# First full version of the pre-activation directional convolution: five hand-synchronised engine programs with split float32r matmuls, a depthwise conv shared between TensorE and VectorE, and a two-image software-pipelined loop

A Trainium2 kernel in raw Bass, reviewed for correctness before it was run.

## The reference

~~~python
import numpy as np
import jax
import jax.numpy as jnp
def _softmax(x, axis=-1):
    return jax.nn.softmax(x, axis=axis)
def _gelu(x):
    return jax.nn.gelu(x, approximate=True)
def _silu(x):
    return jax.nn.silu(x)
def _sigmoid(x):
    return jax.nn.sigmoid(x)
def _layernorm(x, axis=-1, eps=1e-5):
    m = jnp.mean(x, axis=axis, keepdims=True)
    v = jnp.var(x, axis=axis, keepdims=True)
    return (x - m) / jnp.sqrt(v + eps)
def _scatter_add(tgt, idx, src, axis=0):
    return tgt.at[idx].add(src)
def _segment_sum(src, seg, n):
    return jax.ops.segment_sum(src, seg, n)
kernel_name = 'mk_conv_preact_d1_conv_nchw256_efd0a5'
def setup_inputs(seed: int = 0):
    np.random.seed(seed)
    _w = jnp.asarray
    def _rec_inputs():
        import jax
        import jax.numpy as jnp
        _gk = jax.random.key(seed)
        x = -0.0003957 + 1 * jax.random.normal(jax.random.fold_in(_gk, 1), (16, 256, 56, 56), jnp.float32)
        return x
    x = _rec_inputs()
    def _L0_conv_setup():
        import jax, jax.numpy as jnp
        import numpy as np
        OFFSETS8 = ((0, 1), (0, -1), (1, 0), (-1, 0), (1, 1), (1, -1), (-1, 1), (-1, -1))
        DIRS = 8
        key = jax.random.key(seed)
        k1, k2, k3, k4 = jax.random.split(key, 4)
        B, C, H, W = (16, 256, 56, 56)
        x = jax.random.normal(k1, (B, C, H, W), dtype=jnp.float32)
        dw_weight = jax.random.normal(k2, (C, 1, 3, 3), dtype=jnp.float32) * 0.1
        pw_weight = jax.random.normal(k3, (DIRS * C, C), dtype=jnp.float32) * 0.05
        pw_bias = jax.random.normal(k4, (DIRS * C,), dtype=jnp.float32) * 0.01
        return {'x': x, 'dw_weight': dw_weight, 'pw_weight': pw_weight, 'pw_bias': pw_bias}
    _L0_conv_all = _L0_conv_setup()
    _L0_conv_in = {k: v for k, v in _L0_conv_all.items() if k in ('dw_weight', 'pw_weight', 'pw_bias', )}
    del _L0_conv_all
    return {
        "x": x,
        "L0_conv_dw_weight": _L0_conv_in["dw_weight"],
        "L0_conv_pw_weight": _L0_conv_in["pw_weight"],
        "L0_conv_pw_bias": _L0_conv_in["pw_bias"],
    }
def reference(x, L0_conv_dw_weight, L0_conv_pw_weight, L0_conv_pw_bias):
    import jax
    import jax.numpy as jnp
    def _L0_conv_ref(x, dw_weight, pw_weight, pw_bias):
        import jax, jax.numpy as jnp
        import numpy as np
        OFFSETS8 = ((0, 1), (0, -1), (1, 0), (-1, 0), (1, 1), (1, -1), (-1, 1), (-1, -1))
        DIRS = 8
        B, C, H, W = x.shape
        h = jax.lax.conv_general_dilated(x, dw_weight, window_strides=(1, 1), padding=((1, 1), (1, 1)), dimension_numbers=('NCHW', 'OIHW', 'NCHW'), feature_group_count=C)
        h = jax.nn.gelu(h, approximate=False)
        maps = jnp.einsum('bchw,oc->bohw', h, pw_weight) + pw_bias[None, :, None, None]
        maps = maps.reshape(B, DIRS, C, H, W)
        out = jnp.zeros_like(x)
        for i, (dx, dy) in enumerate(OFFSETS8):
            diff = jnp.roll(x, shift=(dy, dx), axis=(-2, -1)) - x
            out = out + maps[:, i] * diff
        return out
    def _gn(v, G=32, eps=1e-5):
        B_, C_, H_, W_ = v.shape
        g = v.reshape(B_, G, C_ // G, H_, W_)
        m = jnp.mean(g, axis=(2, 3, 4), keepdims=True)
        s = jnp.var(g, axis=(2, 3, 4), keepdims=True)
        return ((g - m) / jnp.sqrt(s + eps)).reshape(v.shape)
    def _ln_c(v, eps=1e-6):
        m = jnp.mean(v, axis=1, keepdims=True)
        s = jnp.var(v, axis=1, keepdims=True)
        return (v - m) / jnp.sqrt(s + eps)
    def _ln_t(v, eps=1e-5):
        m = jnp.mean(v, axis=-1, keepdims=True)
        s = jnp.var(v, axis=-1, keepdims=True)
        return (v - m) / jnp.sqrt(s + eps)
    def _to_tokens(v):
        B_, C_, H_, W_ = v.shape
        return v.reshape(B_, C_, H_ * W_).transpose(0, 2, 1)
    def _from_tokens(t, like):
        B_, C_, H_, W_ = like.shape
        return t.transpose(0, 2, 1).reshape(B_, C_, H_, W_)
    x = x + _L0_conv_ref(_gn(x), L0_conv_dw_weight, L0_conv_pw_weight, L0_conv_pw_bias)
    return x
_drawn_inputs = setup_inputs
def setup_inputs(seed=0):
    import zlib
    import numpy as np
    out = dict(_drawn_inputs(seed))
    spreads = {}
    factors = {}
    for name, (base, spread) in spreads.items():
        noise = np.random.default_rng([zlib.crc32(name.encode()), seed]).standard_normal(out[name].shape)
        drawn = base * np.exp(spread * noise) if base else spread * noise
        out[name] = jnp.asarray(drawn.astype(out[name].dtype))
    for name, factor in factors.items():
        out[name] = (out[name] * factor).astype(out[name].dtype)
    return out
~~~

## The kernel

A first version; none has passed the check yet.

The kernel computes group norm, a 3x3 depthwise conv, an exact gelu, a 256-to-2048 pointwise matmul and a sum of eight direction maps times wrapped neighbour differences, then adds the input. Each step handles eight image rows, and a loop body handles two images, so buffer parities stay fixed across trips. Matmul operands are split into float32r high and low parts for near-fp32 accuracy. Opposite directions share one difference plane, and the norm scale is folded into the map bias step so that differences use raw x.

~~~python
import concourse.bass as bass
from concourse import mybir
from contextlib import ExitStack
def preact_directional_conv(nc, x, pw_t, pw_b, dw, out):
    F32, F32R = mybir.dt.float32, mybir.dt.float32r
    ALU, ACT, AX = mybir.AluOpType, mybir.ActivationFunctionType, mybir.AxisListType
    P = 128
    B, C, H, W = x.shape
    HALVES = C // P
    DIRS = 8
    ROWS = 8
    TILES = H // ROWS
    PX = ROWS * W
    HP, WP = H + 2, W + 2
    TR = ROWS + 2
    PLANE = HP * WP
    GROUP = 8
    EPS = 1e-5
    STEPS = 2 * TILES
    BODIES = B // 2
    BANK = 512
    E3 = (ROWS + 1) * WP
    E1 = ROWS * WP
    PAIRS = ((0, 1, 1, WP), (2, 3, 3, 1), (4, 7, 0, WP + 1), (6, 5, 2, WP - 1))
    NP = len(PAIRS)
    TAPS_PE = ((0, 1, 2, 3), (0, 1, 2, 3))
    TAPS_DVE = tuple(tuple(t for t in range(9) if t not in pe) for pe in TAPS_PE)
    ND = max(len(t) for t in TAPS_PE)
    def taps_before(n, g):
        return n * (len(TAPS_DVE[0]) + len(TAPS_DVE[1])) + sum(len(t) for t in TAPS_DVE[:g])
    PAIRS_BODY = STEPS * HALVES * NP
    GROUPS = [q % 3 for q in range(PAIRS_BODY - 1)] + [1]
    def last_user(q):
        p = q - 1
        while GROUPS[p % PAIRS_BODY] != GROUPS[q]:
            p -= 1
        return p
    x_src = x.rearrange("b (g p) h w -> b g p h w", p=P)
    out_dst = out.rearrange("b (g p) h w -> b p g (h w)", p=P)
    ctx = ExitStack()
    with ctx:
        def sb(name, shape, dt=F32):
            return ctx.enter_context(nc.sbuf_tensor(name, shape, dt))
        def sem(name):
            return ctx.enter_context(nc.semaphore(name))
        def window(base, dims):
            return bass.AP(base.tensor, base.offset, [list(base.ap[0])] + [list(d) for d in dims])
        GUARD = 2
        xpad_t = [sb(f"xpad{i}", [P, GUARD + HALVES * PLANE]) for i in range(2)]
        xpad = [t[:, GUARD:].rearrange("p (g r c) -> p g r c", g=HALVES, c=WP) for t in xpad_t]
        xn = [sb(f"xn{i}", [P, HALVES, TR, WP]) for i in range(2)]
        xhi = [sb(f"xhi{i}", [P, HALVES, TR, WP], F32R) for i in range(2)]
        xlo = [sb(f"xlo{i}", [P, HALVES, TR, WP], F32R) for i in range(2)]
        hid = [sb(f"hid{i}", [P, HALVES, PX]) for i in range(2)]
        hhi = [sb(f"hhi{i}", [P, HALVES, PX], F32R) for i in range(2)]
        hlo = [sb(f"hlo{i}", [P, HALVES, PX], F32R) for i in range(2)]
        ediff = [sb(f"ediff{i}", [P, 3 * E3 + E1]) for i in range(2)]
        acc = [sb(f"acc{i}", [P, 2, PX]) for i in range(2)]
        outb = [sb(f"outb{i}", [P, HALVES, PX]) for i in range(2)]
        w_raw = xpad_t[1][:, 0:HALVES * DIRS * C].rearrange("p (k m) -> p k m", k=HALVES)
        w_hi = sb("w_hi", [P, HALVES, DIRS * C], F32R)
        w_lo = sb("w_lo", [P, HALVES, DIRS * C], F32R)
        dw_f = sb("dw_f", [P, HALVES, 9])
        dw_hi = sb("dw_hi", [P, HALVES, 9], F32R)
        dw_lo = sb("dw_lo", [P, HALVES, 9])
        diag_hi = sb("diag_hi", [P, HALVES, ND, P], F32R)
        diag_lo = sb("diag_lo", [P, HALVES, ND, P], F32R)
        ident = sb("ident", [P, P])
        pb_f = sb("pb_f", [P, HALVES, DIRS])
        zeros = sb("zeros", [P, HALVES, 1, WP])
        neg_half = sb("neg_half", [P, HALVES])
        bn = sb("bn", [P, HALVES, TILES, 6])
        moments = sb("moments", [P, 32])
        mom_t = sb("mom_t", [P, 32])
        sums = sb("sums", [P, 4])
        mean_t = sb("mean_t", [P, 32])
        dev_t = sb("dev_t", [P, 32])
        devs_t = sb("devs_t", [P, 32])
        mean_b = sb("mean_b", [P, 32])
        devs_b = sb("devs_b", [P, 32])
        var_eps = sb("var_eps", [P, HALVES])
        neg_mean = sb("neg_mean", [P, HALVES])
        rstd = [sb(f"rstd{i}", [P, HALVES]) for i in range(2)]
        shift = [sb(f"shift{i}", [P, HALVES]) for i in range(2)]
        bias = [sb(f"bias{i}", [P, HALVES, DIRS]) for i in range(2)]
        psum = ctx.enter_context(nc.psum_tensor("psum", [P, 8, BANK], F32))
        def conv_bank(g):
            return psum[:, g, 0:PX]
        def maps(q):
            b = 2 + 2 * GROUPS[q % PAIRS_BODY]
            return psum[:, b:b + 2, 0:PX]
        weights_in = sem("weights_in")
        x_in = [sem(f"x_in{i}") for i in range(2)]
        out_sent = [sem(f"out_sent{i}") for i in range(2)]
        consts = sem("consts")
        split = sem("split")
        stat = sem("stat")
        scales = sem("scales")
        wraps = sem("wraps")
        xn_s = sem("xn_s")
        xhi_s = sem("xhi_s")
        xlo_s = sem("xlo_s")
        conv_s = sem("conv_s")
        tap_s = sem("tap_s")
        gelu_s = sem("gelu_s")
        hhi_s = sem("hhi_s")
        hlo_s = sem("hlo_s")
        ediff_s = sem("ediff_s")
        maps_s = sem("maps_s")
        biased_s = sem("biased_s")
        prod_s = sem("prod_s")
        acc_s = sem("acc_s")
        fold_s = sem("fold_s")
        final_s = sem("final_s")
        PROD0, ACC0, FINAL0 = NP, NP - 1, HALVES
        STAT = HALVES * TILES + 13
        CONSTS_FIRST, CONSTS = 5, 8
        block = ctx.enter_context(nc.Block())
        def loop(engine, body):
            with engine.Fori(0, BODIES - 1) as i:
                body(i * STEPS, i * 2, False)
            body((BODIES - 1) * STEPS, (BODIES - 1) * 2, True)
        @block.sync
        def _(sp):
            def load_image(b, par):
                for g in range(HALVES):
                    sp.dma_start(xpad[par][:, g, 1:H + 1, 1:W + 1], x_src[b, g]).then_inc(x_in[par], 16)
            load_image(0, 0)
            sp.dma_start(dw_f[:], dw.rearrange("(g p) t -> p g t", p=P)).then_inc(weights_in, 16)
            sp.dma_start(pb_f[:], pw_b).then_inc(weights_in, 16)
            sp.dma_start(w_raw, pw_t.rearrange("(k p) m -> p k m", p=P)).then_inc(weights_in, 16)
            sp.wait_ge(split, 2)
            def body(n0, b0, last):
                for nl in range(STEPS):
                    t, par = nl % TILES, (nl // TILES) % 2
                    if t == 0 and not (last and nl):
                        sp.wait_ge(final_s, n0 * 2 + nl * 2 + FINAL0)
                        load_image(b0 + par + 1, 1 - par)
                    sp.wait_ge(final_s, n0 * 2 + (nl * 2 + 2 + FINAL0))
                    sp.dma_start(out_dst[b0 + par, :, :, t * PX:(t + 1) * PX],
                                 outb[nl % 2][:]).then_inc(out_sent[nl % 2], 16)
            loop(sp, body)
            for par in range(2):
                sp.wait_ge(out_sent[par], 16 * B * TILES // 2)
        @block.gpsimd
        def _(pool):
            nc.gpsimd.memset(ident[:], 0.0).then_inc(consts, 1)
            pool.wait_ge(consts, 1)
            nc.gpsimd.affine_select(out=ident[:], in_=ident[:], compare_op=ALU.not_equal, fill=1.0, base=0,
                                    pattern=[[-1, P]], channel_multiplier=1).then_inc(consts, 1)
            nc.gpsimd.memset(neg_half[:], -0.5).then_inc(consts, 1)
            nc.gpsimd.memset(zeros[:], 0.0).then_inc(consts, 1)
            nc.gpsimd.memset(moments[:], 0.0).then_inc(consts, 1)
            nc.gpsimd.memset(xpad_t[0][:, 0:GUARD], 0.0).then_inc(consts, 1)
            for par in range(2):
                nc.gpsimd.memset(xn[par][:], 0.0).then_inc(consts, 1)
            pool.wait_ge(split, 2)
            nc.gpsimd.memset(xpad_t[1][:, 0:GUARD], 0.0).then_inc(consts, 1)
            pool.sem_inc(final_s, FINAL0)
            def norm_scales(j, par):
                pool.wait_ge(stat, j * STAT + STAT)
                nc.gpsimd.tensor_tensor(rstd[par][:], var_eps[:], neg_half[:], ALU.pow).then_inc(scales, 1)
                pool.wait_ge(scales, j * 3 + 1)
                nc.gpsimd.tensor_tensor(shift[par][:], neg_mean[:], rstd[par][:], ALU.mult).then_inc(scales, 1)
                nc.gpsimd.tensor_tensor(bias[par][:], pb_f[:], window(rstd[par][:], [[1, HALVES], [0, DIRS]]),
                                        ALU.mult).then_inc(scales, 1)
            def split_x(n, nl):
                par = nl % 2
                pool.wait_ge(xhi_s, n + 1)
                nc.gpsimd.tensor_tensor(xlo[par][:], xn[par][:], xhi[par][:].bitcast(F32),
                                        ALU.subtract).then_inc(xlo_s, 1)
            def split_h(n, nl):
                par = nl % 2
                pool.wait_ge(hhi_s, n + 1)
                nc.gpsimd.tensor_tensor(hlo[par][:], hid[par][:], hhi[par][:].bitcast(F32),
                                        ALU.subtract).then_inc(hlo_s, 1)
            def differences(n, nl, b, g):
                t, par = nl % TILES, (nl // TILES) % 2
                top = GUARD + g * PLANE + t * ROWS * WP
                above = xpad_t[par][:, top - 1:top]
                center = xpad_t[par][:, top + WP:top + WP + 1]
                left = xpad_t[par][:, top + WP - 1:top + WP]
                if t == 0 and g == 0:
                    pool.wait_ge(wraps, b * 4 + 4)
                pool.wait_ge(prod_s, n * 2 * NP + (g * NP - NP + PROD0))
                nc.gpsimd.tensor_tensor(
                    window(ediff[g][:, 0:1], [[E3, 3], [1, E3]]), window(above, [[1, 3], [1, E3]]),
                    window(center, [[0, 3], [1, E3]]), ALU.subtract).then_inc(ediff_s, 1)
                nc.gpsimd.tensor_tensor(
                    ediff[g][:, 3 * E3:], window(left, [[1, E1]]), window(center, [[1, E1]]),
                    ALU.subtract).then_inc(ediff_s, 1)
            def finish(n, nl, g):
                t, par = nl % TILES, (nl // TILES) % 2
                if g == 0:
                    pool.wait_ge(out_sent[nl % 2], (n - nl) * 8 + 16 * (nl // 2))
                pool.wait_ge(acc_s, n * 2 * (NP - 1) + (g + 1) * (NP - 1) + ACC0)
                o = outb[nl % 2][:, g, :]
                nc.gpsimd.tensor_tensor(o, acc[g][:, 0, :], acc[g][:, 1, :], ALU.subtract).then_inc(fold_s, 1)
                pool.wait_ge(fold_s, n * 2 + g + 1)
                o = o.rearrange("p (r c) -> p r c", c=W)
                nc.gpsimd.tensor_tensor(o, o, xpad[par][:, g, t * ROWS + 1:(t + 1) * ROWS + 1, 1:W + 1],
                                        ALU.add).then_inc(final_s, 1)
            norm_scales(0, 0)
            split_x(0, 0)
            split_x(1, 1)
            differences(0, 0, 0, 0)
            split_h(0, 0)
            split_x(2, 2)
            def body(n0, b0, last):
                for nl in range(STEPS):
                    t, par, n = nl % TILES, nl // TILES, n0 + nl
                    for g in range(HALVES):
                        if g == 0:
                            differences(n, nl, b0 + par, 1)
                            if not (last and nl + 1 >= STEPS):
                                split_h(n + 1, nl + 1)
                        else:
                            if not (last and nl + 1 >= STEPS):
                                differences(n + 1, nl + 1, b0 + (nl + 1) // TILES, 0)
                            if not (last and nl + 3 >= STEPS):
                                split_x(n + 3, nl + 3)
                            if t == 3 and not (last and par):
                                norm_scales(b0 + par + 1, 1 - par)
                        finish(n, nl, g)
            loop(pool, body)
        @block.scalar
        def _(act):
            def wrap(b, par):
                act.wait_ge(x_in[par], (b - par) * 16 + 32)
                v = xpad[par]
                nc.scalar.copy(v[:, :, 1:H + 1, 0:1], v[:, :, 1:H + 1, W:W + 1]).then_inc(wraps, 1)
                nc.scalar.copy(v[:, :, 1:H + 1, W + 1:WP], v[:, :, 1:H + 1, 1:2]).then_inc(wraps, 1)
                act.wait_ge(wraps, b * 4 + 2)
                nc.scalar.copy(v[:, :, 0:1, :], v[:, :, H:H + 1, :]).then_inc(wraps, 1)
                nc.scalar.copy(v[:, :, H + 1:HP, :], v[:, :, 1:2, :]).then_inc(wraps, 1)
            def normalise(nl, b):
                t, par, ip = nl % TILES, nl % 2, (nl // TILES) % 2
                r0, r1 = (1 if t == 0 else 0), (TR - 1 if t == TILES - 1 else TR)
                if t == 0:
                    nc.scalar.copy(xn[par][:, :, 0:1, :], zeros[:]).then_inc(xn_s, 1)
                    act.wait_ge(scales, b * 3 + 3)
                if t == TILES - 1:
                    nc.scalar.copy(xn[par][:, :, TR - 1:TR, :], zeros[:]).then_inc(xn_s, 1)
                for g in range(HALVES):
                    nc.scalar.activation(
                        xn[par][:, g, r0:r1, 1:W + 1], xpad[ip][:, g, t * ROWS + r0:t * ROWS + r1, 1:W + 1],
                        ACT.Identity, bias=shift[ip][:, g:g + 1], scale=rstd[ip][:, g:g + 1]).then_inc(xn_s, 1)
            def split_x_hi(nl, b):
                t, par = nl % TILES, nl % 2
                act.wait_ge(xn_s, b * (2 * TILES + 2) + (2 * (t + 1) + 1 + (t == TILES - 1)))
                nc.scalar.copy(xhi[par][:], xn[par][:]).then_inc(xhi_s, 1)
            def gelu(n, nl, g):
                act.wait_ge(tap_s, taps_before(n, g + 1))
                nc.scalar.activation(hid[nl % 2][:, g, :], conv_bank(g), ACT.Gelu).then_inc(gelu_s, 1)
            def split_h_hi(n, nl):
                act.wait_ge(gelu_s, n * 2 + 2)
                nc.scalar.copy(hhi[nl % 2][:], hid[nl % 2][:]).then_inc(hhi_s, 1)
            def add_bias(n0, q, k):
                ip, g = (q // (2 * NP * TILES)) % 2, (q // NP) % 2
                for side in range(2):
                    d = PAIRS[k][side]
                    act.wait_ge(maps_s, n0 * (4 * NP) + (2 * q + side + 1))
                    m = maps(q)[:, side, :]
                    nc.scalar.activation(m, m, ACT.Identity, bias=bias[ip][:, g, d:d + 1],
                                         scale=rstd[ip][:, g:g + 1]).then_inc(biased_s, 1)
            wrap(0, 0)
            act.wait_ge(consts, CONSTS)
            normalise(0, 0)
            split_x_hi(0, 0)
            normalise(1, 0)
            split_x_hi(1, 0)
            gelu(0, 0, 0)
            gelu(0, 0, 1)
            split_h_hi(0, 0)
            normalise(2, 0)
            split_x_hi(2, 0)
            gelu(1, 1, 0)
            def body(n0, b0, last):
                for nl in range(STEPS):
                    t, par, n = nl % TILES, nl // TILES, n0 + nl
                    more = lambda k: not (last and nl + k >= STEPS)
                    b3 = b0 + (nl + 3) // TILES
                    q = nl * 2 * NP
                    add_bias(n0, q, 0)
                    if more(1):
                        gelu(n + 1, nl + 1, 1)
                    add_bias(n0, q + 1, 1)
                    if more(1):
                        split_h_hi(n + 1, nl + 1)
                    add_bias(n0, q + 2, 2)
                    if more(3):
                        normalise(nl + 3, b3)
                    add_bias(n0, q + 3, 3)
                    if more(3):
                        split_x_hi(nl + 3, b3)
                    add_bias(n0, q + 4, 0)
                    if more(2):
                        gelu(n + 2, nl + 2, 0)
                    add_bias(n0, q + 5, 1)
                    if t == 2 and not (last and par):
                        wrap(b0 + par + 1, 1 - par)
                    add_bias(n0, q + 6, 2)
                    add_bias(n0, q + 7, 3)
            loop(act, body)
        @block.vector
        def _(dve):
            def image_stats(b, par, first, count):
                for c in range(first, first + count):
                    g, t = divmod(c, TILES)
                    if c == 0:
                        dve.wait_ge(x_in[par], (b - par) * 16 + 32)
                    nc.vector.bn_stats(bn[:, g, t, :], xpad[par][:, g, 1 + t * ROWS:1 + (t + 1) * ROWS, 1:W + 1]
                                       ).then_inc(stat, 1)
            def group_stats(b):
                done = [HALVES * TILES]
                def then(ins):
                    ins.then_inc(stat, 1)
                    done[0] += 1
                def wait():
                    dve.wait_ge(stat, b * STAT + done[0])
                by8 = lambda v: v.rearrange("p (a e) -> p a e", e=GROUP)
                wide = lambda v: window(v, [[1, 32 // GROUP], [0, GROUP]])
                wait()
                for g in range(HALVES):
                    then(nc.vector.bn_aggr(moments[:, 2 * g:2 * g + 2], bn[:, g, :, :].rearrange("p t s -> p (t s)")))
                wait()
                then(nc.vector.transpose(mom_t[:], moments[:]))
                wait()
                then(nc.vector.reduce_sum(sums[:], by8(mom_t[:]), axis=AX.X))
                wait()
                then(nc.vector.tensor_scalar(by8(mean_t[:]), wide(sums[:]), 1.0 / GROUP, None, ALU.mult))
                wait()
                then(nc.vector.tensor_tensor(dev_t[:], mom_t[:], mean_t[:], ALU.subtract))
                wait()
                then(nc.vector.tensor_tensor(dev_t[:], dev_t[:], dev_t[:], ALU.mult))
                wait()
                then(nc.vector.reduce_sum(sums[:], by8(dev_t[:]), axis=AX.X))
                wait()
                then(nc.vector.tensor_scalar(by8(devs_t[:]), wide(sums[:]), 1.0 / GROUP, None, ALU.mult))
                wait()
                then(nc.vector.transpose(mean_b[:], mean_t[:]))
                then(nc.vector.transpose(devs_b[:], devs_t[:]))
                wait()
                then(nc.vector.scalar_tensor_tensor(var_eps[:], mean_b[:, 1:4:2], EPS, devs_b[:, 0:3:2],
                                                    ALU.add, ALU.add))
                then(nc.vector.tensor_scalar(neg_mean[:], mean_b[:, 0:3:2], -1.0, None, ALU.mult))
            def multiply(n0, q, k):
                m, g = q // NP, (q // NP) % 2
                if k == 0:
                    dve.wait_ge(ediff_s, n0 * 4 + (2 * m + 2))
                    dve.wait_ge(final_s, n0 * 2 + (m - 1 + FINAL0))
                dve.wait_ge(biased_s, n0 * (4 * NP) + (2 * q + 2))
                _, _, e, step = PAIRS[k]
                diff = window(ediff[g][:, e * E3 + 1:e * E3 + 2], [[step, 2], [WP, ROWS], [1, W]])
                a = maps(q).rearrange("p s (r c) -> p s r c", c=W)
                to = acc[g][:].rearrange("p s (r c) -> p s r c", c=W) if k == 0 else a
                nc.vector.tensor_tensor(to, a, diff, ALU.mult).then_inc(prod_s, 1)
            def accumulate(n0, q, k):
                m, g = q // NP, (q // NP) % 2
                dve.wait_ge(prod_s, n0 * (2 * NP) + (q + 1 + PROD0))
                if k > 1:
                    dve.wait_ge(acc_s, n0 * 2 * (NP - 1) + (m * (NP - 1) + k - 1 + ACC0))
                nc.vector.tensor_tensor(acc[g][:], maps(q), acc[g][:], ALU.add).then_inc(acc_s, 1)
            def tap(n, nl, g, j):
                if j >= len(TAPS_DVE[g]):
                    return
                ky, kx = divmod(TAPS_DVE[g][j], 3)
                if j == 0:
                    dve.wait_ge(conv_s, n * 2 + (g + 1))
                else:
                    dve.wait_ge(tap_s, taps_before(n, g) + j)
                bank = conv_bank(g).rearrange("p (r c) -> p r c", c=W)
                nc.vector.scalar_tensor_tensor(
                    bank, xn[nl % 2][:, g, ky:ky + ROWS, kx:kx + W], dw_f[:, g, TAPS_DVE[g][j]:TAPS_DVE[g][j] + 1],
                    bank, ALU.mult, ALU.add).then_inc(tap_s, 1)
            dve.wait_ge(consts, CONSTS_FIRST)
            image_stats(0, 0, 0, HALVES * TILES)
            group_stats(0)
            dve.wait_ge(weights_in, 48)
            nc.vector.tensor_copy(w_hi[:], w_raw).then_inc(split, 1)
            dve.wait_ge(split, 1)
            nc.vector.tensor_tensor(w_lo[:], w_raw, w_hi[:].bitcast(F32), ALU.subtract).then_inc(split, 1)
            nc.vector.tensor_copy(dw_hi[:], dw_f[:]).then_inc(split, 1)
            dve.wait_ge(split, 3)
            nc.vector.tensor_tensor(dw_lo[:], dw_f[:], dw_hi[:].bitcast(F32), ALU.subtract).then_inc(split, 1)
            dve.wait_ge(split, 4)
            for g in range(HALVES):
                for j, t in enumerate(TAPS_PE[g]):
                    for diag, w in ((diag_hi, dw_hi[:].bitcast(F32)), (diag_lo, dw_lo[:])):
                        nc.vector.tensor_scalar(diag[:, g, j, :], ident[:], w[:, g, t:t + 1], None,
                                                ALU.mult).then_inc(split, 1)
            dve.sem_inc(prod_s, PROD0)
            dve.sem_inc(acc_s, ACC0)
            for n in range(2):
                for g in range(HALVES):
                    for j in range(9):
                        tap(n, n, g, j)
            MEASURE = {(1, 1): 3, (2, 0): 4, (2, 1): 4, (3, 0): 3}
            def body(n0, b0, last):
                for nl in range(STEPS):
                    t, par, n = nl % TILES, nl // TILES, n0 + nl
                    first = 0
                    for g in range(HALVES):
                        q = (nl * 2 + g) * NP
                        taps = not (last and nl + 2 >= STEPS)
                        def beside(j):
                            if taps:
                                tap(n + 2, nl + 2, g, j)
                        measure = MEASURE.get((t, g), 0) if not (last and par) else 0
                        done = sum(v for k, v in MEASURE.items() if k < (t, g))
                        multiply(n0, q, 0)
                        if measure:
                            image_stats(b0 + par + 1, 1 - par, done, measure)
                        multiply(n0, q + 1, 1)
                        beside(0)
                        accumulate(n0, q + 1, 1)
                        beside(1)
                        multiply(n0, q + 2, 2)
                        beside(2)
                        accumulate(n0, q + 2, 2)
                        beside(3)
                        multiply(n0, q + 3, 3)
                        beside(4)
                        accumulate(n0, q + 3, 3)
                        for j in range(5, 9):
                            beside(j)
                        if (t, g) == (3, 0) and not (last and par):
                            group_stats(b0 + par + 1)
            loop(dve, body)
        @block.tensor
        def _(pe):
            def conv(n, nl, g):
                par, bank = nl % 2, conv_bank(g)
                pe.wait_ge(xhi_s, n + 1)
                if not (isinstance(n, int) and n == 0):
                    pe.wait_ge(gelu_s, n * 2 + (g - 1))
                def products(diag, xs, start, stop):
                    for j, t in enumerate(TAPS_PE[g]):
                        ky, kx = divmod(t, 3)
                        last = nc.tensor.matmul(bank, diag[:, g, j, :], xs[par][:, g, ky:ky + ROWS, kx:kx + W],
                                                start=start and j == 0, stop=stop and j == len(TAPS_PE[g]) - 1)
                    return last
                products(diag_hi, xhi, True, False)
                products(diag_lo, xhi, False, False)
                pe.wait_ge(xlo_s, n + 1)
                products(diag_hi, xlo, False, True).then_inc(conv_s, 1)
            def pointwise(n0, n, nl, q, k):
                par, g = nl % 2, (q // NP) % 2
                p = last_user(q)
                if p % NP == 0:
                    pe.wait_ge(prod_s, n0 * (2 * NP) + (p + 1 + PROD0))
                else:
                    pe.wait_ge(acc_s, n0 * 2 * (NP - 1) + ((p // NP) * (NP - 1) + p % NP + ACC0))
                if g == 0 and k == 0:
                    pe.wait_ge(hhi_s, n + 1)
                for side in range(2):
                    col = PAIRS[k][side] * C + g * P
                    steps = [(w, hhi, kk) for kk in range(HALVES) for w in (w_hi, w_lo)]
                    steps += [(w_hi, hlo, kk) for kk in range(HALVES)]
                    for s, (w, h, kk) in enumerate(steps):
                        if g == 0 and k == 0 and side == 0 and s == 2 * HALVES:
                            pe.wait_ge(hlo_s, n + 1)
                        last = nc.tensor.matmul(maps(q)[:, side, :], w[:, kk, col:col + P], h[par][:, kk, :],
                                                start=s == 0, stop=s == len(steps) - 1)
                    last.then_inc(maps_s, 1)
            pe.wait_ge(split, 4 + 2 * sum(len(t) for t in TAPS_PE))
            for n in range(2):
                for g in range(HALVES):
                    conv(n, n, g)
            def body(n0, b0, last):
                for nl in range(STEPS):
                    n = n0 + nl
                    for g in range(HALVES):
                        q = (nl * 2 + g) * NP
                        pointwise(n0, n, nl, q, 0)
                        if not (last and nl + 2 >= STEPS):
                            conv(n + 2, nl + 2, g)
                        for k in range(1, NP):
                            pointwise(n0, n, nl, q + k, k)
            loop(pe, body)
def kernel(x, L0_conv_dw_weight, L0_conv_pw_weight, L0_conv_pw_bias):
    import numpy as np
    import concourse.bacc as bacc
    from concourse.bass_utils import run_bass_kernel_spmd
    x = np.ascontiguousarray(x)
    arrays = {
        "x": x,
        "pw_t": np.ascontiguousarray(np.asarray(L0_conv_pw_weight).T),
        "pw_b": np.ascontiguousarray(np.asarray(L0_conv_pw_bias).reshape(8, -1, 128).transpose(2, 1, 0)),
        "dw": np.ascontiguousarray(L0_conv_dw_weight).reshape(x.shape[1], 9),
    }
    nc = bacc.Bacc("TRN2", target_bir_lowering=False, num_devices=1)
    args = {k: nc.dram_tensor(k, a.shape, mybir.dt.from_np(a.dtype), kind="ExternalInput").ap()
            for k, a in arrays.items()}
    out = nc.dram_tensor("out", x.shape, mybir.dt.float32, kind="ExternalOutput").ap()
    preact_directional_conv(nc, out=out, **args)
    r = run_bass_kernel_spmd(nc, [arrays], core_ids=[0])
    return r.results[0]["out"]
~~~

## The check

The check is the build for the chip, then a run in the instruction-level simulator with its race detector on. The run must end, and the outputs must be finite and agree with the reference within bounds. The ways it can end:

A. it passes
B. a data race: two accesses to the same memory (SBUF, PSUM or DRAM) that nothing orders, a PSUM bank conflict among them
C. a semaphore race: a wait that different increments can meet, or an increment or clear that is not ordered with a wait and can change what the wait sees
D. deadlock or hang: instructions wait on each other for ever, whether the build finds the cycle, the simulator stops, or the run times out
E. NaN or inf turns up in an output or on the way
F. wrong values: finite, but they differ from the reference by more than the check allows
G. a read of memory that was never written or still holds another tile's data, or an access out of bounds
H. the build refuses the kernel: no space, an operand or instruction that the hardware rules do not allow, or a check of the builder such as low-precision accumulation
I. the chip stops the program with an error

## The review, before the run

**PSUM.** Conv uses banks 0 and 1, and the maps use three pairs from bank 2.
- `conv` waits `gelu_s >= n*2 + (g - 1)`. Gelus run in the order (0,0), (0,1), (1,0), so gelu(n-1,g) is number 2n+g-1. This matches.
- VectorE taps wait `conv_s`, and gelu waits `taps_before(n, g + 1)`, which is 10n+5(g+1).
- Map groups repeat with q%3, except that the last of 112 takes group 1. `last_user` gives -4, -1 and -2 for q=0, 1 and 2. The first-trip waits are then prod_s>=1, acc_s>=3 and acc_s>=2, which the seeds of 4 and 3 cover. Later trips name the right instruction.
- `add_bias` touches side 0 while TensorE writes side 1, but each side is its own bank.

**Buffers without their own wait.** `normalise(nl + 3)` overwrites the xn buffer of step n+1 with no explicit wait.
- It follows `gelu(n + 1, nl + 1, 1)` on ScalarE. That gelu implies all taps of n+1, hence both convs, hence `xlo_s >= n+2`. All three readers are finished.
- xhi and xlo are covered by the same chain.
- hid, hhi and hlo are covered because TensorE waits `hlo_s` and ScalarE waits `maps_s` before the overwrite.

**ediff and acc.**
- `differences` waits prod_s>=8n+4g, exactly the count after multiply(n-1,g,3).
- `multiply` at k=0 waits final_s>=2n+g+1, exactly the count after finish(n-1,g).
- `finish` waits acc_s at 6n+3(g+1)+3, which is correct.

**xpad.**
- `w_raw` aliases xpad_t[1]. Both the image-1 load and the guard memset wait `split >= 2`, which follows the w_lo read.
- Later loads wait final_s>=2n+2, after every reader of the previous image in that buffer.
- Nothing waits for the ninth `consts` increment (guard 1). The only reader is GpSimd itself at step 7, after waits on its own later increments and in the same partitions.
- ScalarE wraps write the border while VectorE `bn_stats` reads the interior. No bytes are shared.

**Counts.**
- STAT is 14+13=27, and the group_stats instructions do add to 13.
- MEASURE adds to 14. xn_s rises 16 per image.
- split reaches 4+16=20, as TensorE expects.
- x_in totals and `out_sent` (8·n0+16·(nl//2), final 896) agree.
- The tail guards match across engines for conv, taps, gelu, split and differences.

**Deadlock.** Every engine's step-n wait is met by step n-1, or by work placed earlier in step n. norm_scales at t=3 precedes the normalise that needs it at t=4. The prologue has no cycle: GpSimd waits for split, and VectorE needs only consts 5 from GpSimd before producing it.

**Indices and values.**
- Opposite directions are the negated plane at offsets WP, 1, WP+1 and WP-1, and `acc[:,0]-acc[:,1]` restores the sign.
- The last ediff reads are 521 and 463, in bounds. The last centre read is 3363 of 3364 in its plane.
- Wrap copies columns, waits, then copies full rows, so corners are right. Conv padding is zero in xn.
- Group variance is mean of variances plus variance of means. moments is zeroed before the transpose, which works on 32x32 blocks as the Trainium skill's "VectorE: DVE Perf Modes" says.

**Resources.** SBUF is about 178 KB per partition. All PSUM writes are four bytes wide. VectorE takes one PSUM tensor per instruction, as the Trainium skill's "PSUM — Partial Sum Buffer" requires. GpSimd touches none.

**Least trust.** What remains is operand acceptance: `bn_stats` on an [8,56] view, the conv matmul with a flat 448 output against an [8,56] moving operand starting at odd columns in float32r, and GpSimd `ALU.pow`. All have matching element counts and 4-byte alignment. Precision should hold, since only the low-by-low product is dropped.

Chances: A 66, B 7, C 4, D 4, E 2, F 5, G 2, H 9, I 1.

Forecast: A

## The result

The version passed the check.

## Why

The check passed: the build accepted the kernel, the race detector stayed quiet, and outputs agreed within bounds. No earlier try and no run with a part left out is shown. The orderings below are read from the code, and every slip named is not run.

**Map banks across the back edge.** A body has 112 pairs, and 112 is not a multiple of three. The code looks up the previous tenant with `last_user` instead of assuming q-3. For q=1 the tenant is p=-1, since pair 111 is forced to group 1. TensorE then waits `acc_s >= 6*n0 + 3`, the final accumulate of the previous body. A fixed q-3 would wait for 6·n0+2, one accumulate short, and TensorE could overwrite banks still in use. Group 1 for pair 111 also keeps it from sharing a group with pair 0. That choice affects spacing, because `last_user` would follow either table.

**First trip.** `dve.sem_inc(prod_s, PROD0)`, `dve.sem_inc(acc_s, ACC0)` and `pool.sem_inc(final_s, FINAL0)` let one formula serve every trip. Without the VectorE seeds, TensorE at q=0 would wait `prod_s >= 1`. The first multiply that could raise it itself needs those maps, by way of ScalarE's `biased_s`, so the kernel would hang.

**xn, xhi and xlo reuse.** `normalise(nl + 3, b3)` overwrites the buffer of step n+1 and carries no wait for its readers. It is safe because ScalarE has already passed `gelu(n + 1, nl + 1, 1)`. That gelu waits for `taps_before(n + 1, 2)`, all ten taps. The first tap of each half waits `conv_s`, and each conv waits `xlo_s`. VectorE, TensorE and GpSimd have therefore all finished reading. Moved ahead of that gelu, the write could meet VectorE taps still reading xn.

**Conv banks.** Gelu (n,g) is increment 2n+g+1. The wait `n*2 + (g - 1)` is exactly gelu (n-1,g). At n=1, in the prologue, one less would let a `start` matmul overwrite a bank that gelu (0,g) has yet to read.

**Staging the weights in image buffer 1.** `w_raw` lies in `xpad_t[1]`. Its last reader is the `w_lo` subtract, which raises `split` to 2. The image-1 load and the guard memset both wait for that value.

**Differences and accumulators.** `differences` waits for 8n+4g products including the seed, which is the last multiply that read that half's `ediff`. `multiply` at k=0 waits for 2n+g+1 finals including the seed, which is `finish(n-1, g)`.

**Same-engine dependences.** In-place chains are also waited for: each tap after the first on `tap_s`, each accumulate on `prod_s`, and for k above 1 on `acc_s` as well, and the border rows on `wraps`.

**Values.** Directions 1, 3, 7 and 5 are the negated planes shifted by WP, 1, WP+1 and WP-1, and the fold subtracts them. `rstd` scales both map and bias, so raw-x differences suffice. All group-variance terms use equal counts.

**Not settled.** A pass does not show how wide the numerical margin is. It does not show which of the three split products the bounds actually need.

## On a chip

The Trainium skill's page "VectorE: DVE Perf Modes" warns that dense on-completion semaphore increments from several engines can deadlock a trn2 chip; this kernel increments on nearly every compute instruction of ScalarE, VectorE and GpSimd, and nothing shown says that the simulator models this. Gelu accuracy from the real activation tables, float32r rounding and speed on a chip are not run here.

## The review in hindsight

The forecast was right. Two steps decided it: working `last_user` to -4, -1 and -2 with the seeds that cover them, and following `normalise(nl + 3)` back through gelu, taps, conv and `xlo_s`. The second was a place where no explicit wait exists (hid, hhi and hlo are others), so a scan for wait lines alone could have called it a race.

One flaw is real. The deadlock paragraph says "Every engine's step-n wait is met by step n-1, or by work placed earlier in step n" and, apart from `norm_scales`, traces no chain inside the loop. One tight case deserved it. GpSimd runs `split_x(n + 3, nl + 3)` before `finish(n, nl, 1)`, and it waits for an `xhi_s` that ScalarE raises in the same step only after `add_bias(n0, q + 3, 3)`. That add needs maps from TensorE, which needs VectorE products and accumulates from earlier pairs. None of these needs `finish(n, nl, 1)`, so this wait closes no cycle, but the review did not show it.

The 9 points on H were fair. No page given settles `bn_stats` on a two-dimensional view or GpSimd `ALU.pow`; that was left to the check.

## What to carry to other kernels

When a rotating buffer's count does not divide the loop body, compute the previous tenant at the back edge and check the wait against that tenant, including the first trip's seeds. When an overwrite has no wait of its own, look for an earlier wait on the same engine that already implies every reader is done, and list the readers engine by engine. Such a wait makes program order part of the synchronisation, so moving the instruction ahead of it needs a fresh proof.
